# A change to a kernel

A Trainium2 kernel in Tile for eight cores. Each change is traced through the code before it is run; then its result is given, and at the end why.

## The inputs

From the reference program:

~~~python
kernel_name = 'mk_decoder_postln_d1_seqx_r4_c3e902'
~~~

The reference program's inputs, by name, type and shape, before any split over the cores:

~~~text
x: bfloat16 [8, 256, 512]
ctx_2048: bfloat16 [8, 256, 512]
L0_attn_slope_rate: bfloat16 [16, 1, 1]
L0_attn_Wqkv: bfloat16 [6144, 512]
L0_attn_Wg: bfloat16 [2048, 512]
L0_attn_norm_w: bfloat16 [2048]
L0_attn_Wo: bfloat16 [512, 2048]
L0_xattn_time_decay: bfloat16 [512]
L0_xattn_time_first: bfloat16 [512]
L0_ffn_w_fc: bfloat16 [2048, 512]
L0_ffn_w_proj: bfloat16 [512, 2048]
~~~

## The kernel

This version passes the check below. Parts that the changes do not touch are left out, as marked.

~~~python
import concourse.bass as bass
from concourse import mybir
BF = mybir.dt.bfloat16
F32 = mybir.dt.float32
ALU = mybir.AluOpType
ACT = mybir.ActivationFunctionType
AX = mybir.AxisListType.X
ET = mybir.EngineType
ALL = ("core_a", "core_b", "hbm")
NEG = -1e38
FFN_BIAS = 12.0
MAGIC = 12582912.0
CLIP = (128.0 - 1e-6) / 128.0
TABLES = {"nle": "natural_log_exp_and_others", "silu": "silu_and_others", "gelu": "gelu_and_others"}
def input_shard_spec():
    return {
        "x": (ALL, None, None),
        "ctx_2048": (ALL, None, None),
        "L0_attn_Wqkv": (ALL, None),
        "L0_attn_Wg": (ALL, None),
        "L0_attn_norm_w": (ALL,),
        "L0_attn_Wo": (None, ALL),
        "L0_ffn_w_fc": (ALL, None),
        "L0_ffn_w_proj": (None, ALL),
    }
def flat(ap):
    return ap.rearrange("p a b -> p (a b)")
class Group:
    def __init__(self, tag, shape, dt, closers):
        self.tags = tag if isinstance(tag, tuple) else (tag,)
        self.tag, self.shape, self.dt, self.closers = None, shape, dt, closers
        self.end = 0.0
        self.t = None
class Op:
    __slots__ = ("eng", "dur", "fn", "deps", "rel", "tab", "open", "close", "prio", "start", "end", "lat", "idx", "bias")
class Planner:
    def __init__(self, bufs):
        self.ops, self.lastw, self.readers, self.bufs = [], {}, {}, bufs
    def op(self, eng, dur, fn=None, r=(), w=(), rel=0.0, tab=None, open=None, close=None, lat=0.15, after=(), bias=0.0):
        o = Op()
        o.eng, o.dur, o.fn, o.rel, o.tab, o.open, o.close, o.lat = eng, dur, fn, rel, tab, open, close, lat
        deps = set(after)
        for k in r:
            if k in self.lastw:
                deps.add(self.lastw[k])
            self.readers.setdefault(k, []).append(o)
        for k in w:
            deps.update(self.readers.pop(k, ()))
            if k in self.lastw:
                deps.add(self.lastw[k])
            self.lastw[k] = o
        deps.discard(o)
        o.deps, o.idx, o.start, o.bias = deps, len(self.ops), None, bias
        self.ops.append(o)
        return o
    def plan(self, switch_cost=1.3, slack=0.05):
        for o in self.ops:
            o.prio = 0.0
        for o in reversed(self.ops):
            o.prio += o.dur + o.bias
            for d in o.deps:
                d.prio = max(d.prio, o.prio + d.lat)
        free, atab, opened = {}, None, {}
        todo, out = list(self.ops), []
        while todo:
            cand = {}
            for o in todo:
                if any(d.start is None for d in o.deps):
                    continue
                t = max([o.rel] + [d.end + d.lat for d in o.deps])
                tag = None
                if o.open is not None:
                    tb = None
                    for tg in o.open.tags:
                        gs = opened.setdefault(tg, [])
                        n = self.bufs[tg]
                        if len(gs) >= n and gs[-n].closers > 0:
                            continue
                        tt = max(t, gs[-n].end) if len(gs) >= n else t
                        if tb is None or tt < tb - 0.3:
                            tb, tag = tt, tg
                    if tag is None:
                        continue
                    t = tb
                cand.setdefault(o.eng, []).append((t, o, tag))
            best = None
            for e, l in cand.items():
                f = free.get(e, 0.0)
                t0 = max(f, min(t for t, _, _ in l))
                pick = None
                for t, o, tag in l:
                    if t <= t0 + slack:
                        p = o.prio - (2.5 if e == "A" and o.tab and o.tab != atab else 0.0)
                        if e == "DMA":
                            p = -t
                        if pick is None or p > pick[0]:
                            pick = (p, max(t, t0), o, tag)
                if best is None or pick[1] < best[0]:
                    best = pick[1:]
            t, o, tag = best
            o.start = t
            d = o.dur
            if o.eng == "A" and o.tab and o.tab != atab:
                d += switch_cost
                atab = o.tab
            o.end = t + d
            if o.eng != "X":
                free[o.eng] = o.end
            if o.open is not None:
                o.open.tag = tag
                opened[tag].append(o.open)
            if o.close is not None:
                o.close.closers -= 1
                o.close.end = max(o.close.end, o.end + 0.1)
            todo.remove(o)
            out.append(o)
        out.sort(key=lambda o: (o.start, o.idx))
        return out
def kernel(tc, ins, outs):
    nc = tc.nc
    out = outs[0]
    pe, dve, act, pool, sp = nc.tensor, nc.vector, nc.scalar, nc.gpsimd, nc.sync
    groups = [list(range(8))]
    keep = tc.alloc_tile_pool(name="keep", bufs=1, side="left")
    ps = tc.alloc_tile_pool(name="ps", bufs=1, space=bass.MemoryType.PSUM)
    fr = tc.alloc_tile_pool(name="fr", bufs=1, side="right")
    def T(shape, dt, name, p=keep):
        return p.tile(shape, dt, name=name)
# ... lines 129 to 139 left out
    GT = T([128, 2, 16, 128], BF, "GT")
    ev_g = [T([128, 8, 512], BF, f"evg{i}") for i in range(2)]
    ev_wo = T([128, 8, 1024], BF, "evwo")
    ev_fc = T([128, 8, 1024], BF, "evfc")
    ev_pj = T([128, 8, 1028], BF, "evpj")
    D = T([128, 16, 2, 128], BF, "D")
# ... lines 146 to 152 left out
    tdw128 = T([128, 4], F32, "tdw128")
# ... lines 154 to 160 left out
    P = [T([128, 4, 129], F32, f"P{i}") for i in range(2)]
# ... lines 162 to 165 left out
    EB = T([128, 2, 4, 129], BF, "EB")
    EV = T([128, 4, 129], BF, "EV")
    EY = T([128, 4, 128], BF, "EY")
    EQ = T([128, 2, 512], BF, "EQ")
    AB = [T([128, 2, 4, 129], BF, f"AB{i}") for i in range(2)]
# ... lines 171 to 175 left out
    wr = [T([128, 2, 512], BF, f"wr{i}", fr) for i in range(3)]
    fcraw = T([128, 2, 512], BF, "fcraw", fr)
    pjraw = T([128, 1028], BF, "pjraw", fr)
    nwb = T([128, 2], BF, "nwb", fr)
    nw = T([128, 2], F32, "nw", fr)
    slb = T([128, 16], BF, "slb", fr)
    nsl = T([128, 16], F32, "nsl", fr)
    tdb = T([128, 4], BF, "tdb", fr)
    td4 = T([4, 128], BF, "td4", fr)
    tub = T([128, 4], BF, "tub", fr)
    tri = sq[0][:, 0:128]
    idx = d2
    onesf = m1[:, 0:128]
    pj4 = pjraw[:, 0:1024].rearrange("p (b c) -> p b c", b=4)
    wo4 = flat(wr[1][:]).rearrange("p (b c) -> p b c", b=4)
    ctx = wr[2]
    wq, wg = ins["L0_attn_Wqkv"], ins["L0_attn_Wg"]
    pieces = [("q0", wq, 0, wr[0][:, 0, :]), ("k0", wq, 1, wr[0][:, 1, :]), ("v0", wq, 2, wr[1][:, 0, :]),
              ("g0", wg, 0, wr[1][:, 1, :]), ("q1", wq, 3, wr[2][:, 0, :]), ("k1", wq, 4, wr[2][:, 1, :]),
              ("v1", wq, 5, wr[0][:, 0, :]), ("g1", wg, 1, wr[0][:, 1, :])]
    rawkey = {"q0": "wr00", "k0": "wr01", "v0": "wr10", "g0": "wr11", "q1": "wr20", "k1": "wr21", "v1": "wr00", "g1": "wr01"}
    ev = dict(q0=ev_qkv[0], k0=ev_qkv[1], v0=ev_qkv[2], q1=ev_qkv[3], k1=ev_qkv[4], v1=ev_qkv[5], g0=ev_g[0], g1=ev_g[1])
    cc_cm = tc.collective(
        replica_groups=groups,
        shared_outs=[e[:] for e in ev_qkv + ev_g + [ev_wo, ev_fc, ev_pj]] + [gam_all[:]],
        sems=12,
    )
    cc = cc_cm.__enter__()
    BUFS = {"w": 3, "s": 2, "k": 1, "u": 1, "a": 1}
    pl = Planner(BUFS)
    op = pl.op
    la = {}
    def group(tag, shape, dt=F32, closers=1):
        return Group(tag, shape, dt, closers)
    def opened(g):
        if g.t is None:
            g.t = ps.tile(g.shape, g.dt, name="ps_" + g.tag, tag=g.tag, bufs=BUFS[g.tag])
        return g.t
    def c_ident():
        pool.memset(ident[:], 1.0)
        pool.affine_select(out=ident[:], in_=ident[:], compare_op=ALU.is_equal, fill=0.0, base=0,
                           pattern=[[1, 128]], channel_multiplier=-1)
# ... lines 218 to 222 left out
    def c_tri():
        pool.memset(tri, 1.0)
        pool.affine_select(out=tri, in_=tri, compare_op=ALU.is_ge, fill=0.0, base=0,
                           pattern=[[1, 128]], channel_multiplier=-1)
# ... lines 227 to 247 left out
    op("V", 0.14, lambda: dve.tensor_scalar(idx[:, 128:256], idx[:, 128:256], 0.0, None, ALU.max), r=["d2"], w=["d2"])
    def c_mem0():
        pool.memset(P[0][:, :, 0:1], NEG)
        pool.memset(EB[:, :, :, 0:1], 0.0)
        pool.memset(EV[:, :, 0:1], 0.0)
    def load(eng, fn, t, w, key, rel=0.5):
        isp = eng is sp
        op("SP" if isp else "A", 0.38 if isp else 0.1, fn, w=[key + "_i"] + list(w) + (["sp_order"] if isp else []),
           rel=rel if isp else 0.95, lat=0.0)
        op("X", 0.9, None, r=[key + "_i"], w=[key + "_x"], lat=0.0)
        op("DMA", t, None, r=[key + "_x"], w=list(w) + [key + "_d"], lat=0.7)
    def ld(eng, t, w, key, o, i):
        def f():
            with nc.allow_non_contiguous_dma(reason="small parameter vectors"):
                eng.dma_start(out=o, in_=i)
        return load(eng, f, t, w, key)
    def ldw(i):
        n, src, b, raw = pieces[i]
        ld(sp, 0.4, [rawkey[n]], n, raw, src[b * 128 : (b + 1) * 128, :])
    lanes = []
    def send(name, i, dst, src, keys, t):
        o = op("G", 0.08, lambda: cc.remote_dma_broadcast_einops(dst, src, remote_sem=cc.sems[i], repeat="R p f -> S p R f"),
               r=keys, w=["snd" + name], lat=0.5, after=[lanes[-4]] if len(lanes) >= 4 else [])
        x = op("DMA", t, None, r=["snd" + name] + keys, w=["dma" + name], lat=0.5)
        lanes.append(x)
        op("X", 0.0, lambda: cc.wait_inc(cc.sems[i], 16, acquire=[dst]), r=["dma" + name], w=["ev" + name],
           bias=FFN_BIAS if name in ("fc", "pj") else 0.0)
    def prep_rows(raw, key, n=4):
        g = group("w", [128, 512], BF)
        def f():
            t = opened(g)
            for c in range(4):
                pe.transpose(t[:, c * 128 : (c + 1) * 128], raw[:, c * 128 : (c + 1) * 128], ident[:])
        op("P", 0.3, f, r=[key, "ident"], w=[key + "t"], open=g)
        op("V", 0.33, lambda: dve.tensor_copy(raw, g.t[:]), r=[key + "t"], w=[key], close=g)
    def prep_x(src, key, dst, dkey):
        g = group("w", [128, 4, 256], BF)
        def f():
            t = opened(g)
            for c in range(4):
                for tt in range(2):
                    pe.transpose(t[:, c, tt * 128 : (tt + 1) * 128], src[:, tt, c * 128 : (c + 1) * 128], ident[:])
        op("P", 0.6, f, r=[key, "ident"], w=[key + "t"], open=g)
        op("V", 0.6, lambda: dve.tensor_copy(dst[:], g.t[:]), r=[key + "t"], w=[dkey], close=g)
    def prep_cols(raw4, rawf, key, scaled):
        g = group("w", [128, 1024], BF)
        def f():
            t = opened(g)
            for e in range(2):
                for b in range(4):
                    pe.transpose(t[:, e * 512 + b * 128 : e * 512 + (b + 1) * 128], raw4[:, b, e * 128 : (e + 1) * 128], ident[:])
        def cp():
            if not scaled:
                dve.tensor_copy(rawf, g.t[:])
            else:
                for e in range(2):
                    dve.tensor_scalar(rawf[:, e * 512 : (e + 1) * 512], g.t[:, e * 512 : (e + 1) * 512],
                                      nw[:, e : e + 1], None, ALU.mult)
        op("P", 0.6, f, r=key + ["ident"], w=[key[0] + "t"], open=g)
        op("V", 0.8 if scaled else 0.6, cp, r=[key[0] + "t", "nw"] if scaled else [key[0] + "t"], w=key, close=g)
    ldw(0)
    ld(act, 0.8, ["xt"], "x", xt[:], ins["x"][0].rearrange("(t p) c -> p t c", p=128))
    ld(sp, 0.1, ["slb"], "slb", slb[:], ins["L0_attn_slope_rate"].rearrange("h a b -> (a b) h").to_broadcast([128, 16]))
    ldw(1)
    ld(sp, 0.1, ["tdb"], "tdb", tdb[:], ins["L0_xattn_time_decay"].rearrange("(c p) -> p c", p=128))
    ld(sp, 0.05, ["td4"], "td4", td4[:], ins["L0_xattn_time_decay"].rearrange("(c p) -> c p", p=128))
    ldw(2)
    prep_rows(pieces[0][3], "wr00")
    def prep_send(i):
        n, _, _, raw = pieces[i]
        send(n, i, ev[n][:], raw, [rawkey[n]], 2.95)
    prep_send(0)
    op("V", 0.08, lambda: dve.tensor_scalar(nsl[:], slb[:], -1.0, None, ALU.mult), r=["slb"], w=["nsl"])
    prep_x(xt, "xt", xT, "xT")
    ldw(6)
    ldw(3)
    ldw(4)
    ldw(5)
    ld(sp, 0.8, ["fcr0", "fcr1"], "fc", fcraw[:], ins["L0_ffn_w_fc"].rearrange("(e p) c -> p e c", p=128))
    ld(sp, 0.8, ["pjr"], "pj", pj4, ins["L0_ffn_w_proj"].rearrange("(b p) c -> p b c", p=128))
    ld(sp, 0.1, ["nwb"], "nw", nwb[:], ins["L0_attn_norm_w"].rearrange("(e p) -> p e", p=128))
    ld(sp, 0.2, ["tub"], "tu", tub[:], ins["L0_xattn_time_first"].rearrange("(c p) -> p c", p=128))
    for i in range(1, 6):
        prep_rows(pieces[i][3], rawkey[pieces[i][0]])
        prep_send(i)
    op("A", 0.1, lambda: act.activation(tdw[:], tdb[:], ACT.Exp), r=["tdb"], w=["tdw", "texp"], tab="nle")
    op("A", 0.2, lambda: act.activation(w4[:], td4[:], ACT.Exp), r=["td4"], w=["w4", "texp"], tab="nle")
    for e, (tmp, tkeys) in enumerate(((GT, [f"g0{t}{j}" for t in range(2) for j in range(2)]),
                                      (vv, [f"v0{t}{j}" for t in range(2) for j in range(2)]))):
        arg = tmp[:].rearrange("p t h m -> p (t h m)").bitcast(F32).rearrange("p (h c) -> p h c", h=8)
        for r in range(8):
            op("V", 0.2, lambda r=r, e=e, arg=arg: dve.tensor_scalar(arg[:, r, :], idx[:, 0:256], nsl[:, 2 * r + e : 2 * r + e + 1], None, ALU.mult),
               r=["d2", "nsl"], w=[f"Da{e}{r}"])
        op("A", 1.2, lambda e=e, arg=arg: act.activation(D[:, 8 * e : 8 * e + 8, :, :].rearrange("p h k m -> p h (k m)"), arg, ACT.Exp),
           r=[f"Da{e}{r}" for r in range(8)] + ["texp"], w=[f"Dr{e}"] + tkeys, tab="nle")
    for e in range(2):
        op("V", 0.6, lambda e=e: dve.tensor_tensor(D[:, 8 * e : 8 * e + 8, 1, :], D[:, 8 * e : 8 * e + 8, 1, :],
                                                   tri.unsqueeze(1).to_broadcast([128, 8, 128]), ALU.mult),
           r=[f"Dr{e}", "sq0"], w=[f"D{e}"])
    op("V", 1.14, lambda: dve.tensor_reduce(gam_mine[:, 0:1], flat(fcraw[:]), AX, ALU.add, apply_absolute_value=True),
       r=["fcr0", "fcr1"], w=["gm"])
    op("V", 1.14, lambda: dve.tensor_reduce(gam_mine[:, 1:2], pjraw[:, 0:1024], AX, ALU.add, apply_absolute_value=True),
       r=["pjr"], w=["gm"])
    send("gam", 8, gam_all[:], gam_mine[:], ["gm"], 0.1)
    ldw(7)
    for i in (6, 7):
        prep_rows(pieces[i][3], rawkey[pieces[i][0]])
        prep_send(i)
    ld(sp, 0.8, ["wr10", "wr11"], "wo", wo4, ins["L0_attn_Wo"].rearrange("(b p) c -> p b c", p=128))
    ld(sp, 0.8, ["wr20", "wr21"], "ctx", ctx[:], ins["ctx_2048"][0].rearrange("(t p) c -> p t c", p=128))
    op("V", 0.07, lambda: dve.tensor_scalar(nw[:], nwb[:], 0.5, None, ALU.mult), r=["nwb"], w=["nw"])
    prep_cols(wo4, flat(wr[1][:]), ["wr10", "wr11"], True)
    send("wo", 9, ev_wo[:], flat(wr[1][:]), ["wr10", "wr11"], 5.9)
    gg = group("w", [128, 8, 2])
    op("P", 0.2, lambda: pe.matmul(flat(opened(gg)[:]), lhsT=onesf, rhs=flat(gam_all[:]), start=True, stop=True),
       r=["evgam", "m1"], w=["gg"], open=gg)
    def f_gam():
        dve.tensor_reduce(gsc[:], gg.t[:].rearrange("p a b -> p b a"), AX, ALU.add)
        dve.tensor_scalar(gsc[:], gsc[:], 1.0 / (2048 * 512), None, ALU.mult)
        dve.tensor_scalar(ginv[:], gsc[:], 1e-6, None, ALU.add)
        dve.reciprocal(ginv[:], ginv[:])
    op("V", 0.8, f_gam, r=["gg"], w=["gsc", "ginv"], close=gg)
    for j, (keys, parts) in enumerate(((("fcr0", "fcr1"), [fcraw[:, 0, :], fcraw[:, 1, :]]),
                                       (("pjr", "pjr"), [pjraw[:, 0:512], pjraw[:, 512:1024]]))):
        for k, raw in zip(keys, parts):
            def f_tern(raw=raw, j=j):
                dve.tensor_scalar(m0[:], raw, ginv[:, j : j + 1], 1.0, ALU.mult, ALU.min)
                dve.tensor_scalar(m0[:], m0[:], -1.0, MAGIC, ALU.max, ALU.add)
                dve.tensor_scalar(raw, m0[:], MAGIC, None, ALU.subtract)
            op("V", 1.2, f_tern, r=["ginv"], w=[k, "m0"])
    for e in range(2):
        prep_rows(fcraw[:, e, :], f"fcr{e}")
    send("fc", 10, ev_fc[:], flat(fcraw[:]), ["fcr0", "fcr1"], 5.9)
    def f_rows():
        with nc.allow_low_precision("sums of at most 256 ternary values are exact in bf16"):
            dve.tensor_reduce(pjraw[:, 1024:1028], pj4, AX, ALU.add)
    op("V", 1.14, f_rows, r=["pjr"], w=["pjs"])
    prep_cols(pj4, pjraw[:, 0:1024], ["pjr"], False)
    send("pj", 11, ev_pj[:], pjraw[:], ["pjr", "pjs"], 5.9)
    prep_x(ctx, "wr20", vT, "vT")
    def f_td():
        dve.tensor_scalar(tdw128[:], tdw[:], -128.0, None, ALU.mult)
        dve.tensor_tensor(cwu[:], tdw[:], tub[:], ALU.subtract)
    op("V", 0.2, f_td, r=["tdw", "tub"], w=["tdw128", "cwu"])
    op("G", 0.5, c_mem0, w=["P0c", "EBc", "EVc"], rel=6.0)
    def chunk(n, t, j):
        kind, e = n[0], int(n[1])
        ts = slice(t * 128, (t + 1) * 128)
        hh = e * 8 + 4 * j
        g = group(("w", "a", "u", "k") if e == 0 else "w", [128, 4, 128])
        src = ev[n]
        def f():
            p = opened(g)
            if kind == "v":
                for c in range(4):
                    pe.matmul(p[:], lhsT=xT[:, c, ts], rhs=src[:, 4 * j : 4 * j + 4, c * 128 : (c + 1) * 128],
                              start=(c == 0), stop=(c == 3))
            else:
                for a in range(4):
                    for c in range(4):
                        pe.matmul(p[:, a, :], lhsT=src[:, 4 * j + a, c * 128 : (c + 1) * 128],
                                  rhs=xT[:, c, ts], start=(c == 0), stop=(c == 3))
        def ev_f():
            p = g.t
            if kind == "g":
                act.activation(GT[:, t, hh : hh + 4, :], p[:], ACT.Tanh, scale=0.5)
            else:
                dst = {"q": qT[:, hh : hh + 4, ts], "k": kT[:, hh : hh + 4, ts], "v": vv[:, t, hh : hh + 4, :]}[kind]
                act.activation(dst, p[:], ACT.Silu)
        op("P", 1.05, f, r=["ev" + n, "xT"], w=[f"pc{n}{t}{j}"], open=g)
        op("A", 0.5, ev_f, r=[f"pc{n}{t}{j}"], w=[f"{n}{t}{j}"], close=g, tab="silu")
    nsd = [0]
    def attn(t):
        ts = slice(t * 128, (t + 1) * 128)
        for c4 in range(4):
            e, j = c4 // 2, c4 % 2
            hh = e * 8 + 4 * j
            go = group("w", [128, 4, 128], closers=2)
            qk = [f"g{e}{t}{j}", f"q{e}{t}{j}"] + [f"k{e}{n}{j}" for n in range(t + 1)]
            for a2 in range(2 if t else 1):
                nh = 2 if t else 4
                g = group("s", [128, nh, t + 1, 128])
                si = nsd[0] % 3
                nsd[0] += 1
                h0 = hh + 2 * a2
                sd = sdb[si][:].rearrange("p (a n m) -> p a n m", a=nh, n=t + 1)
                def f_s(g=g, h0=h0, nh=nh):
                    s = opened(g)
                    for a in range(nh):
                        for n in range(t + 1):
                            pe.matmul(s[:, a, n, :], lhsT=kT[:, h0 + a, n * 128 : (n + 1) * 128], rhs=qT[:, h0 + a, ts],
                                      start=True, stop=True)
                def f_d(g=g, h0=h0, nh=nh, sd=sd):
                    dh = D[:, h0 : h0 + nh, :, :] if t else D[:, h0 : h0 + nh, 1:2, :]
                    dve.tensor_tensor(sd, g.t[:], dh, ALU.mult)
                def f_av(h0=h0, nh=nh, sd=sd, a2=a2, go=go):
                    o = opened(go)
                    for a in range(nh):
                        for n in range(t + 1):
                            pe.matmul(o[:, 2 * a2 + a, :], lhsT=vv[:, n, h0 + a, :], rhs=sd[:, a, n, :],
                                      start=(n == 0), stop=(n == t))
                key = f"{t}{c4}{a2}"
                op("P", 0.27, f_s, r=qk, w=["s" + key, "s_order"], open=g)
                op("V", 0.6, f_d, r=["s" + key, f"D{e}"], w=[f"sd{si}"], close=g)
                op("P", 0.27, f_av, r=[f"sd{si}"] + [f"v{e}{n}{j}" for n in range(t + 1)], w=[f"o{t}{c4}"],
                   open=go if a2 == 0 else None)
            s2 = c4 % 2
            op("A", 0.48, lambda go=go, s2=s2: act.activation(sq[s2][:], flat(go.t[:]), ACT.Square),
               r=[f"o{t}{c4}"], w=[f"sq{s2}"], close=go)
            gs = GT[:, t, hh : hh + 4, :]
            op("V", 0.6, lambda go=go, gs=gs: dve.scalar_tensor_tensor(flat(gs), flat(gs), 1.0, flat(go.t[:]), ALU.add, ALU.mult),
               r=[f"o{t}{c4}", f"g{e}{t}{j}"], w=[f"G{t}{c4}"], close=go)
            if c4 == 1:
                op("G", 1.15, lambda: pool.tensor_tensor(sqa[:], sq[0][:], sq[1][:], ALU.add), r=["sq0", "sq1"], w=["sqa"])
            elif c4 == 2:
                op("G", 1.2, lambda: pool.tensor_tensor(sqa[:], sqa[:], sq[0][:], ALU.add), r=["sq0", "sqa"], w=["sqa"])
            elif c4 == 3:
                op("G", 1.2, lambda: pool.tensor_tensor(sqs[:], sqa[:], sq[1][:], ALU.add), r=["sq1", "sqa"], w=["sqs"])
        g = group("w", [128, 1])
        def f_ss():
            p = opened(g)
            for a in range(4):
                pe.matmul(p[:], lhsT=sqs[:, a * 128 : (a + 1) * 128], rhs=ones[:], start=(a == 0), stop=(a == 3))
        op("P", 0.3, f_ss, r=["sqs", "ones"], w=[f"ss{t}"], open=g)
        op("V", 0.07, lambda: dve.tensor_scalar(rm[t][:], g.t[:], 1.0 / 2048, 1.1920929e-07, ALU.mult, ALU.add),
           r=[f"ss{t}"], w=[f"rm{t}"], close=g)
        op("G", 0.5, lambda: pool.tensor_tensor(rm[t][:], rm[t][:], nhalf[:, 0:1], ALU.pow), r=[f"rm{t}", "nhalf"], w=[f"rm{t}"])
    def wo_ln1(t):
        g = group("a", [128, 512])
        for c4 in range(4):
            def f(c4=c4):
                p = opened(g)
                for h in range(4 * c4, 4 * c4 + 4):
                    e, r = h // 8, h % 8
                    pe.matmul(p[:], lhsT=GT[:, t, h, :], rhs=ev_wo[:, r, e * 512 : (e + 1) * 512], start=(h == 0), stop=(h == 15))
            op("P", 1.05, f, r=["evwo", f"G{t}{c4}"], w=[f"wo{t}"], open=g if c4 == 0 else None)
        X = x1[t]
        op("V", 0.66, lambda: dve.scalar_tensor_tensor(X[:], g.t[:], rm[t][:], xt[:, t, :], ALU.mult, ALU.add),
           r=[f"wo{t}", f"rm{t}", "xt"], w=[f"x1{t}"], close=g)
        op("V", 0.6, lambda: dve.bn_stats(st1[t][:], X[:]), r=[f"x1{t}"], w=[f"st1{t}"])
        def f_mv():
            dve.bn_aggr(mv1[t][:], st1[t][:])
            dve.tensor_scalar(rs1[t][:], mv1[t][:, 1:2], 1e-5, None, ALU.add)
        op("V", 0.3, f_mv, r=[f"st1{t}"], w=[f"mv1{t}", f"rs1{t}"])
        op("G", 0.5, lambda: pool.tensor_tensor(rs1[t][:], rs1[t][:], nhalf[:, 0:1], ALU.pow), r=[f"rs1{t}"], w=[f"rs1{t}"])
        op("V", 0.46, lambda: dve.tensor_scalar(X[:], X[:], mv1[t][:, 0:1], rs1[t][:], ALU.subtract, ALU.mult),
           r=[f"rs1{t}", f"mv1{t}"], w=[f"x1{t}"])
    def wkv(t):
        X = x1[t]
        gk = group("k", [128, 4, 128])
        gu = group("u", [128, 512], closers=2)
        Pt, ABt = P[t], AB[t]
        prev = Pt[:, :, 0:128]
        vs = vT[:, :, t * 128 : (t + 1) * 128]
        f4 = lambda a: a.rearrange("p (a b) -> p a b", a=4)
        op("P", 1.05, lambda: pe.matmul(flat(opened(gk)[:]), lhsT=w4[:], rhs=flat(rampB[:]), start=True, stop=False),
           r=["w4", "ramp"], w=[f"kp{t}"], open=gk)
        def f_k():
            for c in range(4):
                pe.matmul(gk.t[:, c, :], lhsT=X[:, c * 128 : (c + 1) * 128], rhs=identf[:], start=False, stop=(c == 3))
        op("P", 1.05, f_k, r=[f"x1{t}", "identf"], w=[f"kp{t}"])
        op("P", 1.05, lambda: pe.matmul(opened(gu)[:], lhsT=identf[:], rhs=X[:], start=True, stop=False),
           r=[f"x1{t}", "identf"], w=[f"u{t}"], open=gu)
        if t == 1:
            op("G", 0.2, lambda: pool.tensor_tensor(Pt[:, :, 0:1], P[0][:, :, 128:129], tdw128[:].unsqueeze(2), ALU.add),
               r=["P0", "tdw128"], w=["P1c"])
            def f_c():
                pool.tensor_copy(EB[:, 1, :, 0:1], AB[0][:, 1, :, 128:129])
                pool.tensor_copy(EV[:, :, 0:1], AB[0][:, 0, :, 128:129])
            op("G", 0.3, f_c, r=["AB00", "AB10"], w=["EBc", "EVc"])
        for c in range(4):
            op("V", 0.38, lambda c=c: dve.tensor_tensor_scan(Pt[:, c, 1:129], zero_bc, gk.t[:, c, :], Pt[:, c, 0:1], ALU.add, ALU.max),
               r=[f"kp{t}", f"P{t}c", "zero"], w=[f"P{t}"] if c == 3 else [f"P{t}_{c}"])
        op("V", 0.6, lambda: dve.tensor_tensor(f4(d0[:]), prev, gk.t[:], ALU.subtract),
           r=[f"P{t}", f"P{t}_0", f"P{t}_1", f"P{t}_2", f"P{t}c", f"kp{t}"], w=["d0"], close=gk)
        op("V", 0.34, lambda: dve.tensor_scalar(m1[:], d0[:], -1.0, 0.0, ALU.mult, ALU.min), r=["d0"], w=["m1"])
        op("V", 0.34, lambda: dve.tensor_scalar(m0[:], d0[:], 0.0, None, ALU.min), r=["d0"], w=["m0"])
        op("G", 1.2, lambda: pool.tensor_tensor(f4(d2[:]), f4(d0[:]), cwu[:].unsqueeze(2).to_broadcast([128, 4, 128]), ALU.add),
           r=["d0", "cwu"], w=["d2"])
        op("A", 0.52, lambda: act.activation(EB[:, 1, :, 1:129], f4(m1[:]), ACT.Exp), r=["m1"], w=["EB1"], tab="nle", lat=0.25)
        op("A", 0.52, lambda: act.activation(EB[:, 0, :, 1:129], f4(m0[:]), ACT.Exp), r=["m0"], w=["EB0"], tab="nle", lat=0.25)
        op("A", 0.52, lambda: act.activation(m1[:], d2[:], ACT.Relu), r=["d2"], w=["m1"], tab="nle")
        op("A", 0.52, lambda: act.activation(d2[:], d2[:], ACT.Relu, scale=-1.0), w=["d2"], tab="nle")
        op("A", 0.52, lambda: act.activation(EQ[:, 1, :], m1[:], ACT.Exp, scale=-1.0), r=["m1"], w=["EQ1"], tab="nle", lat=0.25)
        op("A", 0.52, lambda: act.activation(flat(EY[:]), d2[:], ACT.Exp, scale=-1.0), r=["d2"], w=["EY"], tab="nle", lat=0.25)
        op("V", 0.34, lambda: dve.tensor_tensor(EV[:, :, 1:129], EB[:, 1, :, 1:129], vs, ALU.mult), r=["EB1", "vT"], w=["EV"])
        op("G", 1.1, lambda: pool.tensor_tensor(f4(EQ[:, 0, :]), f4(EQ[:, 1, :]), vs, ALU.mult), r=["EQ1", "vT"], w=["EQ0"])
        op("V", 1.12, lambda: dve.tensor_tensor_scan(flat(ABt[:, 1]), flat(EB[:, 0]), flat(EB[:, 1]), 0.0, ALU.mult, ALU.add),
           r=["EB0", "EB1", "EBc"], w=[f"AB1{t}"])
        op("V", 1.12, lambda: dve.tensor_tensor_scan(flat(ABt[:, 0]), flat(EB[:, 0]), flat(EV[:]), 0.0, ALU.mult, ALU.add),
           r=["EB0", "EV", "EBc", "EVc"], w=[f"AB0{t}"])
        op("V", 0.34, lambda: dve.tensor_tensor(den[:], EY[:], ABt[:, 1, :, 0:128], ALU.mult), r=["EY", f"AB1{t}"], w=["den"])
        op("V", 0.34, lambda: dve.tensor_tensor(den[:], den[:], f4(EQ[:, 1, :]), ALU.add), r=["EQ1"], w=["den"])
        op("A", 0.52, lambda: act.activation(d0[:], flat(den[:]), ACT.Ln), r=["den"], w=["d0"], tab="nle", lat=0.25)
        op("A", 0.52, lambda: act.activation(flat(den[:]), d0[:], ACT.Exp, scale=-1.0), r=["d0"], w=["den"], tab="nle", lat=0.25)
        op("V", 0.34, lambda: dve.tensor_tensor(EY[:], EY[:], ABt[:, 0, :, 0:128], ALU.mult), r=[f"AB0{t}"], w=["EY"])
        op("V", 0.34, lambda: dve.tensor_tensor(EY[:], EY[:], f4(EQ[:, 0, :]), ALU.add), r=["EQ0"], w=["EY"])
        op("V", 0.34, lambda: dve.tensor_tensor(EY[:], EY[:], den[:], ALU.mult), r=["den"], w=["EY"])
        def f_y():
            for c in range(4):
                pe.matmul(gu.t[:, c * 128 : (c + 1) * 128], lhsT=EY[:, c, :], rhs=ident[:], start=False, stop=(c == 3))
        op("P", 0.27, f_y, r=["EY", "ident"], w=[f"u{t}"])
        return gu
# ... lines 551 to 554 left out
    def f_switch():
        cc_cm.__exit__(None, None, None)
        fr.release()
        p = tc.alloc_tile_pool(name="la", bufs=1, side="right", reuse_waits="tile")
        la["pool"] = p
        for t in range(2):
            for nm, shape, dt in (("osb", [128, 512], BF), ("ov", [128, 8, 512], BF), ("xb", [128, 512], BF),
# ... lines 562 to 564 left out
                la[nm, t] = p.tile(shape, dt, name=f"{nm}{t}")
        for nm, shape, dt in (("junk", [128, 512], BF), ("junka", [128, 512], BF), ("sw4", [128, 4], F32), ("swb", [128, 512], F32)):
            la[nm] = p.tile(shape, dt, name=nm)
        cm = tc.collective(replica_groups=groups, shared_outs=[la["ov", t][:] for t in range(2)], sems=2)
        cc2["cm"] = cm
        cc2["h"] = cm.__enter__()
    def post_switch():
        op("X", 0.0, f_switch, r=["evgam", "evwo", "evfc", "evpj"],
           w=[k for k in list(pl.readers) + list(pl.lastw) if k.startswith(("wr", "fcr", "pjr", "pjs", "nwb", "nw", "slb", "nsl", "tdb", "td4", "tub", "evq", "evk", "evv", "evg"))] + ["LA"])
        op("V", 0.1, lambda: dve.tensor_reduce(la["sw4"][:], ev_pj[:, :, 1024:1028].rearrange("p r b -> p b r"), AX, ALU.add),
           r=["LA", "evpj"], w=["sw4"])
        g = group("w", [128, 512])
        def f():
            p = opened(g)
            for b in range(4):
                pe.matmul(p[:, b * 128 : (b + 1) * 128], lhsT=la["sw4"][:, b : b + 1].to_broadcast([128, 128]), rhs=identf[:],
                          start=True, stop=True)
        op("P", 1.05, f, r=["sw4", "identf"], w=["swp"], open=g)
        op("A", 0.5, lambda: act.activation(la["swb"][:], g.t[:], ACT.Copy, scale=-1.0), r=["swp"], w=["swb"], close=g)
    def ln2(t, gu):
        S = lambda a, b=None: la["sm", t][:, a : (b or a + 1)]
        K = lambda n: f"{n}_{t}"
        op("V", 0.6, lambda: dve.bn_stats(la["st", t][:, 0:6], gu.t[:]), r=["LA", f"u{t}"], w=[K("st")])
        op("V", 0.2, lambda: dve.bn_aggr(S(0, 2), la["st", t][:, 0:6]), r=[K("st")], w=[K("mv")])
        op("V", 0.66, lambda: dve.tensor_scalar(la["xb", t][:], gu.t[:], S(0), None, ALU.subtract, ALU.max, accum_out=S(6)),
           r=[K("mv")], w=[K("xb"), K("mx")], close=gu)
        def f_ve():
            dve.tensor_scalar(S(2), S(1), 1e-5, None, ALU.add)
            dve.tensor_scalar(S(3), S(1), 1.0 + 1e-6, 1e-11, ALU.mult, ALU.add)
        op("V", 0.14, f_ve, r=[K("mv")], w=[K("ve")])
        op("G", 0.66, lambda: pool.tensor_tensor(S(2, 4), S(2, 4), nhalf[:], ALU.pow), w=[K("ve")])
        op("V", 0.46, lambda: dve.tensor_scalar(la["junk"][:], la["xb", t][:], 0.0, None, ALU.add, ALU.min, accum_out=S(7)),
           r=[K("xb")], w=[K("mn"), "junk"])
        op("V", 0.2, lambda: dve.tensor_reduce(S(8), S(6, 8), AX, ALU.max, apply_absolute_value=True), r=[K("mx"), K("mn")], w=[K("gam")])
        op("V", 0.2, lambda: dve.tensor_scalar(S(9, 11), pmc[:], S(8), None, ALU.mult), r=[K("gam"), "pmc"], w=[K("hl")])
        op("V", 0.33, lambda: dve.tensor_scalar(la["xb", t][:], la["xb", t][:], S(9), S(10), ALU.min, ALU.max), r=[K("hl")], w=[K("xb")])
        g = group("w", [128, 512], BF)
        def f():
            p = opened(g)
            for c in range(4):
                pe.transpose(p[:, c * 128 : (c + 1) * 128], la["xb", t][:, c * 128 : (c + 1) * 128], ident[:])
        op("P", 0.27, f, r=[K("xb")], w=[K("xp")], open=g)
        op("V", 0.33, lambda: dve.tensor_copy(la["x2T", t][:], g.t[:]), r=[K("xp")], w=[K("x2T")], close=g)
        def f_sc():
            pool.tensor_tensor(S(4), S(3), gsc[:, 0:1], ALU.mult)
            pool.tensor_tensor(S(5), S(0), S(2), ALU.mult)
            pool.tensor_scalar(S(5), S(5), -1.0, 0.0, ALU.mult, ALU.add)
        op("G", 0.4, f_sc, r=[K("ve"), K("mv"), "gsc"], w=[K("sc")])
        op("A", 0.57, lambda: act.activation(la["x2", t][:], gu.t[:], ACT.Identity, scale=S(2), bias=S(5)),
           r=[K("sc"), K("ve"), f"u{t}"], w=[K("x2")], close=gu)
    def ffn(t):
        S = lambda a, b=None: la["sm", t][:, a : (b or a + 1)]
        K = lambda n: f"{n}_{t}"
        H = lambda q: la["h", t][:, q * 512 : (q + 1) * 512]
        sth = lambda: la["sth", t]
        ext = lambda: la["ext", t]
        for q in range(4):
            e, rg = q // 2, q % 2
            g = group("w", [128, 4, 128])
            def f(g=g, e=e, rg=rg):
                p = opened(g)
                for c in range(4):
                    pe.matmul(p[:], lhsT=la["x2T", t][:, c * 128 : (c + 1) * 128],
                              rhs=ev_fc[:, 4 * rg : 4 * rg + 4, e * 512 + c * 128 : e * 512 + (c + 1) * 128],
                              start=(c == 0), stop=(c == 3))
            op("P", 1.05, f, r=[K("x2T"), "evfc"], w=[K(f"hp{q}")], open=g)
            op("A", 0.66, lambda g=g, q=q: act.activation(H(q), flat(g.t[:]), ACT.Gelu, scale=S(4), accum_out=sth()[:, 0, q : q + 1]),
               r=[K(f"hp{q}"), K("sc")], w=[K(f"h{q}"), K(f"hs{q}")], close=g, tab="gelu", lat=0.25)
            op("V", 0.34, lambda q=q: dve.tensor_scalar(la["junk"][:], H(q), 0.0, None, ALU.add, ALU.max, accum_out=ext()[:, 0, q : q + 1]),
               r=[K(f"h{q}")], w=[K(f"ex{q}"), "junk"], lat=0.05)
            op("V", 0.34, lambda q=q: dve.tensor_scalar(la["junk"][:], H(q), 0.0, None, ALU.add, ALU.min, accum_out=ext()[:, 1, q : q + 1]),
               r=[K(f"h{q}")], w=[K(f"en{q}"), "junk"], lat=0.05)
            op("A", 0.66, lambda q=q: act.activation(la["junka"][:], H(q), ACT.Square, accum_out=sth()[:, 1, q : q + 1]),
               r=[K(f"h{q}")], w=[K(f"hq{q}"), "junka"])
        def f_mean():
            dve.tensor_reduce(S(11), sth()[:, 0, :], AX, ALU.add)
            dve.tensor_scalar(S(11), S(11), 1.0 / 2048, None, ALU.mult)
        op("V", 0.35, f_mean, r=[K(f"hs{q}") for q in range(4)], w=[K("mh")])
        def f_gam():
            dve.tensor_scalar(flat(ext()[:]), flat(ext()[:]), S(11), None, ALU.subtract)
            dve.tensor_reduce(S(12), flat(ext()[:]), AX, ALU.max, apply_absolute_value=True)
            dve.tensor_scalar(S(13, 15), pmc[:], S(12), S(11), ALU.mult, ALU.add)
        op("V", 0.6, f_gam, r=[K("mh")] + [K(f"e{c}{q}") for q in range(4) for c in "xn"], w=[K("hh")])
        ga = group(("a", "k") if t else "a", [128, 512])
        for q in range(4):
            op("V", 0.33, lambda q=q: dve.tensor_scalar(H(q), H(q), S(13), S(14), ALU.min, ALU.max), r=[K("hh")], w=[K(f"h{q}")])
            g = group("w", [128, 512], BF)
            def f(g=g, q=q):
                p = opened(g)
                for c in range(4):
                    pe.transpose(p[:, c * 128 : (c + 1) * 128], H(q)[:, c * 128 : (c + 1) * 128], ident[:])
# ... lines 656 to 658 left out
                op("V", 0.33, lambda g=g, hT=hT: dve.tensor_copy(hT(), g.t[:]), r=[K(f"tp{q}")], w=[K(f"hT{q}")], close=g)
# ... lines 660 to 662 left out
            def f(q=q):
                p = opened(ga)
                for k in range(4 * q, 4 * q + 4):
                    e, r = k // 8, k % 8
                    pe.matmul(p[:], lhsT=la["hT", t][:, k, :], rhs=ev_pj[:, r, e * 512 : (e + 1) * 512], start=(k == 0), stop=(k == 15))
# ... lines 668 to 675 left out
        op("V", 0.1, lambda: dve.tensor_reduce(S(16), sth()[:, 1, :], AX, ALU.add), r=[K(f"hq{q}") for q in range(4)], w=[K("rh")])
        op("G", 1.5, f_rh, r=[K("mh")], w=[K("rh")])
        op("V", 0.66, lambda: dve.scalar_tensor_tensor(la["x2", t][:], la["swb"][:], S(17), la["x2", t][:], ALU.mult, ALU.add),
           r=[K("rh"), "swb"], w=[K("x2")])
        u3 = lambda: la["u3", t][:]
        op("V", 0.66, lambda: dve.scalar_tensor_tensor(u3(), ga.t[:], S(16), la["x2", t][:], ALU.mult, ALU.add),
           r=[K("pj"), K("x2"), K("rh")], w=[K("u3")], close=ga)
        op("V", 0.6, lambda: dve.bn_stats(la["st", t][:, 6:12], u3()), r=[K("u3")], w=[K("st3")])
        def f_mv():
            dve.bn_aggr(S(18, 20), la["st", t][:, 6:12])
            dve.tensor_scalar(S(20), S(19), 1e-5, None, ALU.add)
        op("V", 0.3, f_mv, r=[K("st3")], w=[K("mv3")])
        op("G", 0.5, lambda: pool.tensor_tensor(S(20), S(20), nhalf[:, 0:1], ALU.pow), w=[K("mv3")])
        op("V", 0.46, lambda: dve.tensor_scalar(la["osb", t][:], u3(), S(18), S(20), ALU.subtract, ALU.mult), r=[K("mv3"), K("u3")], w=[K("osb")])
        def f_send():
            h = cc2["h"]
            h.remote_dma_broadcast_einops(la["ov", t][:], la["osb", t][:], remote_sem=h.sems[t], repeat="R p f -> S p R f")
        op("G", 0.1, f_send, r=[K("osb")], w=[K("ov")], lat=4.0)
        def f_store():
            h = cc2["h"]
            h.wait_inc(h.sems[t], 16, acquire=[la["ov", t][:]])
            sp.dma_start(out=out[:, t * 128 : (t + 1) * 128, :].rearrange("b p f -> p b f"), in_=la["ov", t][:])
        op("SP", 3.0, f_store, r=[K("ov")], w=[K("done")])
    for n, _, _, _ in pieces:
        for t in range(2):
            for j in range(2):
                chunk(n, t, j)
    attn(0)
    wo_ln1(0)
    gu0 = wkv(0)
    attn(1)
    wo_ln1(1)
    post_switch()
    ln2(0, gu0)
    gu1 = wkv(1)
    ffn(0)
    ln2(1, gu1)
    ffn(1)
    plan = pl.plan()
    with tc.manual_schedule(engines={ET.PE, ET.DVE, ET.Activation, ET.SP, ET.Pool}):
        tab = None
        for o in plan:
            if o.eng == "A" and o.tab and o.tab != tab:
                tab = o.tab
                act.preload_act_table_set(TABLES[tab])
            if o.fn is not None:
                o.fn()
    cc2["cm"].__exit__(None, None, None)
    la["pool"].release()
# ... lines 725 to 727 left out
~~~

## The check

Each version is built for the chip and then run in the instruction-level simulator with its race detector on. The run must end, and the outputs must be finite and agree with the reference within bounds. A version can fail by a data race, a semaphore race, a deadlock, NaN or inf, wrong values, a read of memory that it has not written, or a refusal by the build. The simulator fills memory that was never written with NaN and refuses most reads of bytes that still belong to an earlier tile. Tile gives a tile its slot at its first write; tiles of one tag take their slots in the order in which the code first writes them, while other ready work may be reordered; a deadlock over slots is found when the kernel is built.

## Change 1, to the kernel above

~~~diff
--- before.py
+++ after.py
@@ -8,7 +8,7 @@
 ET = mybir.EngineType
 ALL = ("core_a", "core_b", "hbm")
 NEG = -1e38
-FFN_BIAS = 12.0
+BIAS = {}
 MAGIC = 12582912.0
 CLIP = (128.0 - 1e-6) / 128.0
 TABLES = {"nle": "natural_log_exp_and_others", "silu": "silu_and_others", "gelu": "gelu_and_others"}
@@ -32,10 +32,10 @@
         self.end = 0.0
         self.t = None
 class Op:
-    __slots__ = ("eng", "dur", "fn", "deps", "rel", "tab", "open", "close", "prio", "start", "end", "lat", "idx", "bias")
+    __slots__ = ("eng", "dur", "fn", "deps", "rel", "tab", "open", "close", "prio", "start", "end", "lat", "idx", "bias", "npred", "succ", "ready", "stage")
 class Planner:
     def __init__(self, bufs):
-        self.ops, self.lastw, self.readers, self.bufs = [], {}, {}, bufs
+        self.ops, self.lastw, self.readers, self.bufs, self.stage = [], {}, {}, bufs, ""
     def op(self, eng, dur, fn=None, r=(), w=(), rel=0.0, tab=None, open=None, close=None, lat=0.15, after=(), bias=0.0):
         o = Op()
         o.eng, o.dur, o.fn, o.rel, o.tab, o.open, o.close, o.lat = eng, dur, fn, rel, tab, open, close, lat
@@ -50,53 +50,62 @@
                 deps.add(self.lastw[k])
             self.lastw[k] = o
         deps.discard(o)
-        o.deps, o.idx, o.start, o.bias = deps, len(self.ops), None, bias
+        o.deps, o.idx, o.start, o.bias, o.stage = deps, len(self.ops), None, bias, self.stage
         self.ops.append(o)
         return o
-    def plan(self, switch_cost=1.3, slack=0.05):
+    def plan(self, bias, switch_cost=1.3, slack=0.05):
         for o in self.ops:
-            o.prio = 0.0
+            o.prio, o.succ, o.npred, o.ready = 0.0, [], len(o.deps), o.rel
         for o in reversed(self.ops):
             o.prio += o.dur + o.bias
             for d in o.deps:
                 d.prio = max(d.prio, o.prio + d.lat)
+                d.succ.append(o)
+        for o in self.ops:
+            o.prio += bias.get(o.stage, 0.0)
         free, atab, opened = {}, None, {}
-        todo, out = list(self.ops), []
-        while todo:
-            cand = {}
-            for o in todo:
-                if any(d.start is None for d in o.deps):
+        avail = {}
+        for o in self.ops:
+            if o.npred == 0:
+                avail.setdefault(o.eng, []).append(o)
+        out, left = [], len(self.ops)
+        while left:
+            best = None
+            for e, l in avail.items():
+                if not l:
                     continue
-                t = max([o.rel] + [d.end + d.lat for d in o.deps])
-                tag = None
-                if o.open is not None:
-                    tb = None
-                    for tg in o.open.tags:
-                        gs = opened.setdefault(tg, [])
-                        n = self.bufs[tg]
-                        if len(gs) >= n and gs[-n].closers > 0:
+                f = free.get(e, 0.0)
+                cand = []
+                for o in l:
+                    t, tag = o.ready, None
+                    if o.open is not None:
+                        tb = None
+                        for tg in o.open.tags:
+                            gs = opened.setdefault(tg, [])
+                            n = self.bufs[tg]
+                            full = len(gs) >= n
+                            if full and gs[-n].closers > 0:
+                                continue
+                            tt = max(t, gs[-n].end) if full else t
+                            if tb is None or tt < tb - 0.3:
+                                tb, tag = tt, tg
+                        if tag is None:
                             continue
-                        tt = max(t, gs[-n].end) if len(gs) >= n else t
-                        if tb is None or tt < tb - 0.3:
-                            tb, tag = tt, tg
-                    if tag is None:
-                        continue
-                    t = tb
-                cand.setdefault(o.eng, []).append((t, o, tag))
-            best = None
-            for e, l in cand.items():
-                f = free.get(e, 0.0)
-                t0 = max(f, min(t for t, _, _ in l))
+                        t = tb
+                    cand.append((t, o, tag))
+                if not cand:
+                    continue
+                t0 = max(f, min(c[0] for c in cand))
                 pick = None
-                for t, o, tag in l:
+                for t, o, tag in cand:
                     if t <= t0 + slack:
-                        p = o.prio - (2.5 if e == "A" and o.tab and o.tab != atab else 0.0)
-                        if e == "DMA":
-                            p = -t
+                        p = -t if e == "DMA" else o.prio - (2.5 if e == "A" and o.tab and o.tab != atab else 0.0)
                         if pick is None or p > pick[0]:
                             pick = (p, max(t, t0), o, tag)
                 if best is None or pick[1] < best[0]:
                     best = pick[1:]
+            if best is None:
+                raise RuntimeError("the plan is stuck")
             t, o, tag = best
             o.start = t
             d = o.dur
@@ -112,7 +121,13 @@
             if o.close is not None:
                 o.close.closers -= 1
                 o.close.end = max(o.close.end, o.end + 0.1)
-            todo.remove(o)
+            avail[o.eng].remove(o)
+            left -= 1
+            for q in o.succ:
+                q.npred -= 1
+                q.ready = max(q.ready, o.end + o.lat)
+                if q.npred == 0:
+                    avail.setdefault(q.eng, []).append(q)
             out.append(o)
         out.sort(key=lambda o: (o.start, o.idx))
         return out
@@ -270,8 +285,7 @@
                r=keys, w=["snd" + name], lat=0.5, after=[lanes[-4]] if len(lanes) >= 4 else [])
         x = op("DMA", t, None, r=["snd" + name] + keys, w=["dma" + name], lat=0.5)
         lanes.append(x)
-        op("X", 0.0, lambda: cc.wait_inc(cc.sems[i], 16, acquire=[dst]), r=["dma" + name], w=["ev" + name],
-           bias=FFN_BIAS if name in ("fc", "pj") else 0.0)
+        op("X", 0.0, lambda: cc.wait_inc(cc.sems[i], 16, acquire=[dst]), r=["dma" + name], w=["ev" + name])
     def prep_rows(raw, key, n=4):
         g = group("w", [128, 512], BF)
         def f():
@@ -323,8 +337,6 @@
     ldw(3)
     ldw(4)
     ldw(5)
-    ld(sp, 0.8, ["fcr0", "fcr1"], "fc", fcraw[:], ins["L0_ffn_w_fc"].rearrange("(e p) c -> p e c", p=128))
-    ld(sp, 0.8, ["pjr"], "pj", pj4, ins["L0_ffn_w_proj"].rearrange("(b p) c -> p b c", p=128))
     ld(sp, 0.1, ["nwb"], "nw", nwb[:], ins["L0_attn_norm_w"].rearrange("(e p) -> p e", p=128))
     ld(sp, 0.2, ["tub"], "tu", tub[:], ins["L0_xattn_time_first"].rearrange("(c p) -> p c", p=128))
     for i in range(1, 6):
@@ -344,20 +356,26 @@
         op("V", 0.6, lambda e=e: dve.tensor_tensor(D[:, 8 * e : 8 * e + 8, 1, :], D[:, 8 * e : 8 * e + 8, 1, :],
                                                    tri.unsqueeze(1).to_broadcast([128, 8, 128]), ALU.mult),
            r=[f"Dr{e}", "sq0"], w=[f"D{e}"])
+    ldw(7)
+    for i in (6, 7):
+        prep_rows(pieces[i][3], rawkey[pieces[i][0]])
+        prep_send(i)
+    ld(sp, 0.8, ["wr10", "wr11"], "wo", wo4, ins["L0_attn_Wo"].rearrange("(b p) c -> p b c", p=128))
+    pl.stage = "wop"
+    op("V", 0.07, lambda: dve.tensor_scalar(nw[:], nwb[:], 0.5, None, ALU.mult), r=["nwb"], w=["nw"])
+    prep_cols(wo4, flat(wr[1][:]), ["wr10", "wr11"], True)
+    send("wo", 9, ev_wo[:], flat(wr[1][:]), ["wr10", "wr11"], 5.9)
+    op("V", 0.1, lambda: (dve.memset(fcraw[:, 0, 0:1], 0.0), dve.memset(pjraw[:, 0:1], 0.0)), r=["wr10"], w=["fcr0", "fcr1", "pjr"])
+    ld(sp, 0.8, ["fcr0", "fcr1"], "fc", fcraw[:], ins["L0_ffn_w_fc"].rearrange("(e p) c -> p e c", p=128))
+    ld(sp, 0.8, ["pjr"], "pj", pj4, ins["L0_ffn_w_proj"].rearrange("(b p) c -> p b c", p=128))
+    ld(sp, 0.8, ["wr20", "wr21"], "ctx", ctx[:], ins["ctx_2048"][0].rearrange("(t p) c -> p t c", p=128))
+    pl.stage = "gam"
     op("V", 1.14, lambda: dve.tensor_reduce(gam_mine[:, 0:1], flat(fcraw[:]), AX, ALU.add, apply_absolute_value=True),
        r=["fcr0", "fcr1"], w=["gm"])
     op("V", 1.14, lambda: dve.tensor_reduce(gam_mine[:, 1:2], pjraw[:, 0:1024], AX, ALU.add, apply_absolute_value=True),
        r=["pjr"], w=["gm"])
     send("gam", 8, gam_all[:], gam_mine[:], ["gm"], 0.1)
-    ldw(7)
-    for i in (6, 7):
-        prep_rows(pieces[i][3], rawkey[pieces[i][0]])
-        prep_send(i)
-    ld(sp, 0.8, ["wr10", "wr11"], "wo", wo4, ins["L0_attn_Wo"].rearrange("(b p) c -> p b c", p=128))
-    ld(sp, 0.8, ["wr20", "wr21"], "ctx", ctx[:], ins["ctx_2048"][0].rearrange("(t p) c -> p t c", p=128))
-    op("V", 0.07, lambda: dve.tensor_scalar(nw[:], nwb[:], 0.5, None, ALU.mult), r=["nwb"], w=["nw"])
-    prep_cols(wo4, flat(wr[1][:]), ["wr10", "wr11"], True)
-    send("wo", 9, ev_wo[:], flat(wr[1][:]), ["wr10", "wr11"], 5.9)
+    pl.stage = "tern"
     gg = group("w", [128, 8, 2])
     op("P", 0.2, lambda: pe.matmul(flat(opened(gg)[:]), lhsT=onesf, rhs=flat(gam_all[:]), start=True, stop=True),
        r=["evgam", "m1"], w=["gg"], open=gg)
@@ -384,6 +402,7 @@
     op("V", 1.14, f_rows, r=["pjr"], w=["pjs"])
     prep_cols(pj4, pjraw[:, 0:1024], ["pjr"], False)
     send("pj", 11, ev_pj[:], pjraw[:], ["pjr", "pjs"], 5.9)
+    pl.stage = "ctx"
     prep_x(ctx, "wr20", vT, "vT")
     def f_td():
         dve.tensor_scalar(tdw128[:], tdw[:], -128.0, None, ALU.mult)
@@ -391,6 +410,7 @@
     op("V", 0.2, f_td, r=["tdw", "tub"], w=["tdw128", "cwu"])
     op("G", 0.5, c_mem0, w=["P0c", "EBc", "EVc"], rel=6.0)
     def chunk(n, t, j):
+        pl.stage = f"c{n}{t}"
         kind, e = n[0], int(n[1])
         ts = slice(t * 128, (t + 1) * 128)
         hh = e * 8 + 4 * j
@@ -418,6 +438,7 @@
         op("A", 0.5, ev_f, r=[f"pc{n}{t}{j}"], w=[f"{n}{t}{j}"], close=g, tab="silu")
     nsd = [0]
     def attn(t):
+        pl.stage = f"attn{t}"
         ts = slice(t * 128, (t + 1) * 128)
         for c4 in range(4):
             e, j = c4 // 2, c4 % 2
@@ -473,6 +494,7 @@
            r=[f"ss{t}"], w=[f"rm{t}"], close=g)
         op("G", 0.5, lambda: pool.tensor_tensor(rm[t][:], rm[t][:], nhalf[:, 0:1], ALU.pow), r=[f"rm{t}", "nhalf"], w=[f"rm{t}"])
     def wo_ln1(t):
+        pl.stage = f"wo{t}"
         g = group("a", [128, 512])
         for c4 in range(4):
             def f(c4=c4):
@@ -493,6 +515,7 @@
         op("V", 0.46, lambda: dve.tensor_scalar(X[:], X[:], mv1[t][:, 0:1], rs1[t][:], ALU.subtract, ALU.mult),
            r=[f"rs1{t}", f"mv1{t}"], w=[f"x1{t}"])
     def wkv(t):
+        pl.stage = f"wkv{t}"
         X = x1[t]
         gk = group("k", [128, 4, 128])
         gu = group("u", [128, 512], closers=2)
@@ -569,6 +592,7 @@
         cc2["cm"] = cm
         cc2["h"] = cm.__enter__()
     def post_switch():
+        pl.stage = 'sw'
         op("X", 0.0, f_switch, r=["evgam", "evwo", "evfc", "evpj"],
            w=[k for k in list(pl.readers) + list(pl.lastw) if k.startswith(("wr", "fcr", "pjr", "pjs", "nwb", "nw", "slb", "nsl", "tdb", "td4", "tub", "evq", "evk", "evv", "evg"))] + ["LA"])
         op("V", 0.1, lambda: dve.tensor_reduce(la["sw4"][:], ev_pj[:, :, 1024:1028].rearrange("p r b -> p b r"), AX, ALU.add),
@@ -582,6 +606,7 @@
         op("P", 1.05, f, r=["sw4", "identf"], w=["swp"], open=g)
         op("A", 0.5, lambda: act.activation(la["swb"][:], g.t[:], ACT.Copy, scale=-1.0), r=["swp"], w=["swb"], close=g)
     def ln2(t, gu):
+        pl.stage = f"ln2{t}"
         S = lambda a, b=None: la["sm", t][:, a : (b or a + 1)]
         K = lambda n: f"{n}_{t}"
         op("V", 0.6, lambda: dve.bn_stats(la["st", t][:, 0:6], gu.t[:]), r=["LA", f"u{t}"], w=[K("st")])
@@ -613,6 +638,7 @@
         op("A", 0.57, lambda: act.activation(la["x2", t][:], gu.t[:], ACT.Identity, scale=S(2), bias=S(5)),
            r=[K("sc"), K("ve"), f"u{t}"], w=[K("x2")], close=gu)
     def ffn(t):
+        pl.stage = f"fc{t}"
         S = lambda a, b=None: la["sm", t][:, a : (b or a + 1)]
         K = lambda n: f"{n}_{t}"
         H = lambda q: la["h", t][:, q * 512 : (q + 1) * 512]
@@ -639,6 +665,7 @@
         def f_mean():
             dve.tensor_reduce(S(11), sth()[:, 0, :], AX, ALU.add)
             dve.tensor_scalar(S(11), S(11), 1.0 / 2048, None, ALU.mult)
+        pl.stage = f"pj{t}"
         op("V", 0.35, f_mean, r=[K(f"hs{q}") for q in range(4)], w=[K("mh")])
         def f_gam():
             dve.tensor_scalar(flat(ext()[:]), flat(ext()[:]), S(11), None, ALU.subtract)
@@ -711,7 +738,7 @@
     ffn(0)
     ln2(1, gu1)
     ffn(1)
-    plan = pl.plan()
+    plan = pl.plan(BIAS)
     with tc.manual_schedule(engines={ET.PE, ET.DVE, ET.Activation, ET.SP, ET.Pool}):
         tab = None
         for o in plan:
~~~

### Trace

1. Hunks in order.
 - `FFN_BIAS` is replaced by `BIAS = {}`; `Op.__slots__` gains four names; `Planner` gains `stage`.
 - `plan(bias)` is rewritten with successor lists, counts and a stuck check.
 - `send` loses its bias on `fc` and `pj`.
 - The loads of `fcraw` and `pjraw` leave their early place.
 - The `v1`, `g1`, `wo` and `nw` work moves ahead of the gam reductions. A DVE memset of `fcraw[:, 0, 0:1]` and `pjraw[:, 0:1]` is new, and the fc, pj and ctx loads follow it.
 - `pl.stage` assignments are added, and the call becomes `pl.plan(BIAS)`.
 - No shape, pool, tag count or semaphore index changes: sems 0..11 of 12 are used, `gam` keeps 8, `wo` 9, `fc` 10, `pj` 11.

2. New names. `npred`, `succ`, `ready` and `prio` are set for all ops in the first loop of `plan`; `stage` is set in `op`. All are in the slots. The only reader of the old constant was the `bias=` argument in `send`, which is removed. `pl` exists before any nested function that uses it runs, so `pl.stage = "wop"` is legal.

3. Is the new planner equivalent? `deps` is a set, so `npred = len(o.deps)` matches one append to each `d.succ`. Every dependency has a smaller index, so the reversed pass finishes `o.prio` before using it. `q.ready = max(q.ready, o.end + o.lat)` builds the same maximum as the old `d.end + d.lat` with `o.rel`. An op enters `avail` once, at count 0, and leaves through `avail[o.eng].remove(o)`. The iteration over `avail.items()` ends before the `setdefault` that may add an engine, so no dictionary changes while walked. `bias.get(o.stage, 0.0)` is 0 for all. Only tie order and the lost 12.0 change.

4. Can the plan get stuck on PSUM tags? `k` has one slot. `gk` of `wkv(0)` and of `wkv(1)` both need only `w4` and `ramp`, so either could open first. If t=1 opened first, its close would need `P1c`, which reads `P0`, which needs the other `gk`: a cycle. Priorities decide. The t=0 chain is first matmul, `f_k`, scan to `P0`, the G op writing `P1c`, then the t=1 scans; the t=1 chain from its first matmul reaches those scans directly through `f_k`. So t=0 has strictly larger priority, both become ready together, and `p > pick[0]` takes t=0 first. No stage bias disturbs this.

5. Tag `u` holds one: `gu` of t=1 first would block, since its `EY` write waits for the reader `f_y` of t=0. The opener reads `x1{t}`. `x10` comes from `attn(0)` and one `a` group, while `x11` needs `attn(1)`; score groups are serialised by `"s_order"`, so t=0 scores are issued first. The only way for t=1 to lead is to open `a` far earlier for `wo1`, yet `G1*` follows the later scores. The plan also favours t=0 by its longer tail. Nothing in the diff turns this round.

6. Tag `w` has three slots. Each prep, chunk and `hp` group is closed by a V or A op that needs no other `w`. `go` closes after its last `f_av`, which needs an `s` slot and an `sd` buffer; `sd` is freed by earlier `f_av` ops, whose `go` opens no later. `gg` opens only after `evgam` is planned, and `f_gam` closes it on its own. All openers are on P with monotone start, so the order in `opened[tag]` equals the emission order.

7. The moved loads. `fcraw` and `pjraw` are allocated in `fr`, and the first writer is now the memset: `[128, 1]` bf16 in SBUF, legal on DVE. The op lists `r=["wr10"]`, `w=["fcr0", "fcr1", "pjr"]`, so it follows the write of `wr10` by `prep_cols`. The fc load's SP op has `w` with `fcr0` and so depends on the memset; the DMA rewrites both whole areas, including the zeroed column. DVE write then DMA write of the same tile is a tracked WAW that Tile puts a wait on, as all semaphores are Tile's.

8. Does anything read those bytes before the load? The readers are the two `tensor_reduce` ops for `gam_mine`, `f_tern`, `prep_rows`, `f_rows`, `prep_cols` and the fc and pj sends, all later in program order with keys `fcr*` or `pjr`. `pjraw[:, 1024:1028]` is written by `f_rows` under `pjs`, and the pj send reads both `pjr` and `pjs`. No unwritten column goes out.

9. Source reuse in `wr`. The load of `wo` writes `wr10` and `wr11` after `prep_send(2)` and `prep_send(3)`; `ctx` writes `wr20` and `wr21` after sends 4 and 5; `ldw(7)` writes `wr01` after send 1. In `send` the G op and the DMA op both read the keys, so the later load depends on both. `nw` is produced before `prep_cols(wo4, ..., True)` and carried in its `r`.

10. Could SP wait in a ring? SP order by `sp_order` becomes `wo`, `fc`, `pj`, `ctx`. The fc issue waits on the memset, which waits on the transposes of `wo`, which need the `wo` load: earlier on the same queue. The `wo` load needs sends of `v0` and `g0`, whose raw loads precede it. No engine needs `ctx` before that. The chain has one direction, so the stall ends.

11. Sends. The order is now indices 0 to 7, then `wo`, `gam`, `fc`, `pj`; `lanes[-4]` only points backward. Each has its own semaphore with one wait for 16, so no increment of another send meets a wait. The plan has no data-dependent branch, so all eight cores issue the same order, and `gam` leaves each core before its `gg` matmul is needed.

12. Aliased scratch. `onesf` is `m1[:, 0:128]`; the `gg` matmul reads key `m1` and is declared before `wkv`, whose write of `m1` then depends on it. `m0` in `f_tern` is declared before the `wkv` writes as well. `f_tern` arriving later only delays `wkv`.

13. The switch. `f_switch` reads `evgam`, `evwo`, `evfc`, `evpj` and claims keys beginning with `wr`, `fcr`, `pjr`, `pjs`, `evq` and so on. That covers the new memset, the moved loads and `wr20t` of ctx, so `fr.release()` is emitted after all of them. The printed part of `f_switch` exits `cc` there, and every `wait_inc` is behind one of these keys. Part of the function is left out and is untouched.

14. Numbers. No arithmetic operand changes, and gam is reduced from the same loaded weights. PSUM flags and ACT table choices follow each op, and `preload_act_table_set` follows the new order through `tab`.

15. Weighing. The riskiest access is the memset ahead of the fc and pj loads, closed by the loads' `w=list(w)` with `fcr0`, `fcr1`, `pjr`. The next risk is a stuck or cyclic plan from the changed priorities, closed for `k` by the longer chain through `P1c`, and less formally for `u`. No failure is found; the forecast is a pass, with a small remainder for a deadlock over slots.

Verdict before the run: it passes the check (chance of passing: 85 in 100).

### Result

The version read memory that it had not written, or went out of bounds.

~~~text
concourse.bass_interp.WorkerFailure: Worker process crashed during simulation: 1 (exit code 1), 2 (exit code 1), 3 (exit code 1), 4 (exit code 1), 5 (exit code 1), 6 (exit code 1), 7 (exit code 1), 8 (exit code 1)
Worker 1 raised RuntimeError: Attempt to read data for sbuf tensor P0_141 (id: 44) accessed memory that's partially uninitialized
(The other workers' errors are in this exception's `raised`, and on stderr.)
~~~

## Trying a fix

The message names `P0_141`, likely the tile `P[0]`, read while partly unwritten. The Pool op in `wkv(1)` reads `P[0][:, :, 128:129]`, all four slices, but lists only `"P0"`, the key of scan c=3. Scans 0 to 2 write `P0_0` to `P0_2`. Scan 3 also feeds `P1c`, so the planner may rank it first; Pool can then start 0.15 after it, while three scans of 0.38 remain, and is emitted before some of them. The rewritten `plan` without the 12.0 bias likely exposed this order. The repair must supply the three missing keys at that reader, as the `d0` op does. The same slip: `tkeys` claims half of the heads of `GT` and `vv`, though `arg` covers all; the g1 and v1 keys are added.

~~~diff
--- before.py
+++ after.py
@@ -345,6 +345,6 @@
     op("A", 0.1, lambda: act.activation(tdw[:], tdb[:], ACT.Exp), r=["tdb"], w=["tdw", "texp"], tab="nle")
     op("A", 0.2, lambda: act.activation(w4[:], td4[:], ACT.Exp), r=["td4"], w=["w4", "texp"], tab="nle")
-    for e, (tmp, tkeys) in enumerate(((GT, [f"g0{t}{j}" for t in range(2) for j in range(2)]),
-                                      (vv, [f"v0{t}{j}" for t in range(2) for j in range(2)]))):
+    for e, (tmp, tkeys) in enumerate(((GT, [f"g{i}{t}{j}" for i in range(2) for t in range(2) for j in range(2)]),
+                                      (vv, [f"v{i}{t}{j}" for i in range(2) for t in range(2) for j in range(2)]))):
         arg = tmp[:].rearrange("p t h m -> p (t h m)").bitcast(F32).rearrange("p (h c) -> p h c", h=8)
         for r in range(8):
@@ -534,5 +534,5 @@
         if t == 1:
             op("G", 0.2, lambda: pool.tensor_tensor(Pt[:, :, 0:1], P[0][:, :, 128:129], tdw128[:].unsqueeze(2), ALU.add),
-               r=["P0", "tdw128"], w=["P1c"])
+               r=["P0", "P0_0", "P0_1", "P0_2", "tdw128"], w=["P1c"])
             def f_c():
                 pool.tensor_copy(EB[:, 1, :, 0:1], AB[0][:, 1, :, 128:129])
~~~

All four scans of t=0 now precede the Pool read in the plan, so column 128 of every slice is written. The added head keys only make later chunk writes follow the `Exp` that reads the scratch. Every new edge points to an earlier op, so no cycle in the dependencies arises. The plan shifts a little, and a second missing key or a slot deadlock could show; a pass is still the likelier result. Chance of passing: 86 in 100.

The patched version passed the check.

By the code, the three added keys put the Pool read behind all four scans in any plan, and the pass agrees; the patched version was not run on a chip. The `tkeys` hunk orders other accesses, those to the scratch in `GT` and `vv`, and was not tested alone. Two reasons given above are wrong. "so the planner may rank it first": feeding `P1c` gives scan 3 no higher priority, as the four scans tie. "without the 12.0 bias": the rewritten `plan` did expose the order, but not through the bias, since no scan leads to `evfc` or `evpj` and so the bias never reached their priorities.

## Why change 1 failed

The rule comes from the code: the planner holds a read only behind the earlier writers of the keys that its op declares (`r=` and `w=`), the earlier readers of its `w=` keys, the ops in `after=`, the closers of a slot that it has to wait for, and whatever those in turn depend on, and ops are emitted in planned start order.

The four scans have equal priority: each feeds the `d0` subtract, and that path outweighs the one through `P1c`. The old loop walked `todo` in program order, so `p > pick[0]` kept c=0 first and c=3 last; that protected the passing kernel. The new `d.succ.append(o)` runs inside `reversed(self.ops)`, so whichever of the scans' shared predecessors is planned last releases c=3 first. If the scans then run back to back, c=3 ends at 0.38 and Pool, if free, reads at 0.53, while c=1 starts at 0.76 and c=0 at 1.14. The read is emitted before those two writes.

A chip would be harmed: the emitted program reads stale bytes into the carry of `wkv(1)`.

The trace in hindsight. Step 3 stopped short. It rightly noted "Only tie order and the lost 12.0 change" and moved on, without asking which ties exist or whether the declared keys hold under another order. It also missed that filling `succ` in the reversed pass flips the order of successors.

Step 4 walked the exact place, "scan to `P0`, the G op writing `P1c`", treating four scans as one and `P0` as the whole tile. The text `w=[f"P{t}"] if c == 3 else [f"P{t}_{c}"]`, beside the `d0` op that lists all four keys and the `P1c` op that lists one, shows the gap.

Step 15 was wrong to call the memset the riskiest access: the unsafe one was the Pool read of `P[0]`. The slot deadlock kept as the remainder was not what the run met, and the patched version did not meet it either.

To carry over. When a list scheduler is rewritten, check how it now breaks equal-priority ties, and for each op compare every slice it reads or writes with the keys it declares and the order that follows from them through earlier ops, above all where a loop's last trip alone writes the common key.
